# A change to a kernel

A Trainium2 kernel in raw Bass. Each change is traced through the code before it is run; then its result is given, and at the end why.

## The inputs

From the reference program:

~~~python
kernel_name = 'mk_gnn_resnorm_d4_gnn_r16_0a25a1'
~~~

The reference program's inputs, by name, type and shape:

~~~text
x: float32 [3125, 256]
src: int32 [53125]
dst: int32 [53125]
edge_type_3: int32 [53125]
edge_type_8: int32 [53125]
edge_weight: float32 [53125]
node_type_4: int32 [3125]
L0_gnn_W: float32 [256, 256]
L0_gnn_M: float32 [256, 256]
L1_gnn_W0: float32 [256, 256]
L1_gnn_al0: float32 [4, 64]
L1_gnn_ar0: float32 [4, 64]
L1_gnn_b0: float32 [256]
L1_gnn_W1: float32 [256, 256]
L1_gnn_al1: float32 [4, 64]
L1_gnn_ar1: float32 [4, 64]
L1_gnn_b1: float32 [256]
L2_gnn_W_Q: float32 [3, 4, 8, 32, 32]
L2_gnn_W_K: float32 [3, 4, 8, 32, 32]
L2_gnn_W_V: float32 [3, 4, 8, 32, 32]
L2_gnn_W_E: float32 [3, 3, 8, 32, 32]
L2_gnn_mu: float32 [3, 8, 3]
L2_gnn_Wo: float32 [3, 256, 256]
L2_gnn_bo: float32 [3, 256]
L2_gnn_ln1_g: float32 [3, 256]
L2_gnn_ln1_b: float32 [3, 256]
L2_gnn_ln2_g: float32 [3, 256]
L2_gnn_ln2_b: float32 [3, 256]
L2_gnn_w1: float32 [3, 256, 1024]
L2_gnn_b1: float32 [3, 1024]
L2_gnn_w2: float32 [3, 1024, 256]
L2_gnn_b2: float32 [3, 256]
L2_gnn_out_g: float32 [256]
L2_gnn_out_b: float32 [256]
L3_gnn_weight: float32 [8, 8192]
~~~

## The kernel

This version passes the check below. Parts that the changes do not touch are left out, as marked.

~~~python
from collections import namedtuple
from contextlib import ExitStack, contextmanager
import numpy as np
import concourse.bass as bass
from concourse import mybir
F32 = mybir.dt.float32
BF16 = mybir.dt.bfloat16
I32 = mybir.dt.int32
ALU = mybir.AluOpType
ACT = mybir.ActivationFunctionType
AX = mybir.AxisListType
P = 128
# ... lines 13 to 25 left out
PAIRS = (E + 255 * T) // 256
PAIRS += -PAIRS % 8
CH = 2 * PAIRS
BODY = 8
CHS = (E + (P - 1) * T) // P
# ... lines 31 to 33 left out
NW = CH // WC
NWS = -(-CHS // WC)
# ... lines 36 to 47 left out
Lay = namedtuple("Lay", "nw pair tile lo lo_row pen link")
# ... lines 49 to 57 left out
    def wait(self, at=None):
# ... lines 59 to 74 left out
def build(nc, io):
    out = io["out"]
    rec = nc.dram_tensor("rec", ((CHS + 2) * P, REC), F32, kind="Internal").ap()
    tab_y = nc.dram_tensor("tab_y", ((T + 1) * P, D), F32, kind="Internal").ap()
    tab_z = nc.dram_tensor("tab_z", (NP, W8), F32, kind="Internal").ap()
    tab_kv = nc.dram_tensor("tab_kv", (3 * NP, D + W8), F32, kind="Internal").ap()
    keep_x = nc.dram_tensor("keep_x", (P, T * D), F32, kind="Internal").ap()
    keep_h = nc.dram_tensor("keep_h", (P, T * D), F32, kind="Internal").ap()
    keep_i8 = nc.dram_tensor("keep_i8", (P, CHS), I32, kind="Internal").ap()
    keep_w = nc.dram_tensor("keep_w", (P, CHS), F32, kind="Internal").ap()
    keep_lo = nc.dram_tensor("keep_lo", (P, CHS), F32, kind="Internal").ap()
    keep_ts = nc.dram_tensor("keep_ts", (1, CHS), I32, kind="Internal").ap()
    lo_row_s = nc.dram_tensor("lo_row_s", (1, CHS * P), BF16, kind="Internal").ap()
    keep_lp = nc.dram_tensor("keep_lp", (P, CH), F32, kind="Internal").ap()
    keep_tp = nc.dram_tensor("keep_tp", (1, PAIRS), I32, kind="Internal").ap()
    keep_pen = nc.dram_tensor("keep_pen", (P, NW * (P + 1)), BF16, kind="Internal").ap()
    keep_link = nc.dram_tensor("keep_link", (P, NW * 2 * LH), BF16, kind="Internal").ap()
    lo_row_p = nc.dram_tensor("lo_row_p", (1, CH * P), BF16, kind="Internal").ap()
    tab_h = nc.dram_tensor("tab_h", (8 * NP, D), F32, kind="Internal").ap()
# ... lines 94 to 153 left out
    with ExitStack() as sorting:
# ... lines 155 to 278 left out
        with stage() as s:
# ... lines 280 to 324 left out
            py = s.ps("py", [P, 512])
# ... lines 326 to 334 left out
            with nc.Block() as blk:
# ... lines 336 to 471 left out
                def _(e):
                    L = Link(e, s_v)
                    nc.vector.memset(ty_i[:, :], 0).then_inc(s_tz, 1)
                    B = Link(e, s_vp)
                    nc.vector.tensor_reduce(tot[:, :], pref[:, :, 1:EJ + 1], AX.X, ALU.add).then_inc(s_tp, 1)
                    B.do(nc.vector.memset(zero[:, :], 0.0))
                    B.do(nc.vector.memset(send[:, 0:1], 0.0))
                    e.wait_ge(s_mp, 1)
                    B.step(nc.vector.tensor_scalar(chunks_i[:, :], pty[:, T:2 * T], float(P - 1), None, ALU.add))
                    B.step(nc.vector.tensor_scalar(chunks_i[:, :], chunks_i[:, :], 7, None, ALU.logical_shift_right))
                    B.step(nc.vector.tensor_copy(chunks[:, :], chunks_i[:, :]))
                    B.step(nc.vector.tensor_tensor_scan(send[:, 1:T + 1], zero[:, :], chunks[:, :], 0.0, ALU.add, ALU.add))
                    B.step(nc.vector.scalar_tensor_tensor(base[:, :], send[:, 0:T], float(P), pty[:, 0:T], ALU.mult, ALU.add))
                    for t in range(T):
                        B.do(nc.vector.tensor_tensor_scan(pref[:, t, 1:EJ], pref[:, t, 1:EJ], pref[:, t, 1:EJ],
                                                          base[:, t:t + 1], ALU.add, ALU.max))
                    B.do(nc.vector.tensor_copy(pref[:, :, 0], base[:, :]))
                    B.wait()
                    e.sem_inc(s_pr, 1)
                    e.wait_ge(s_tri, 4)
                    for u in range(NSORT):
# ... lines 493 to 495 left out
                        if u == 0:
                            e.wait_ge(s_up, 4)
                            B.do(nc.vector.tensor_tensor(own[:, 0, :], send[0:T, 1:T + 1], ident[0:T, 0:T], ALU.mult))
                            B.do(nc.vector.tensor_copy(qp_f[:, :], q_i[:, 0:PAIRS]))
                            B.step(nc.vector.tensor_copy(q_f[:, :], q_i[:, :]))
                            B.step(nc.vector.tensor_reduce(ends[:, 0:1], own[:, 0, :], AX.X, ALU.add))
                            nc.vector.tensor_scalar(q_f[:, :], q_f[:, :], ends[:, 0:1], None, ALU.is_ge).then_inc(s_qt, 1)
                        if u == 2:
                            e.wait_ge(s_qm, 1)
                            nc.vector.tensor_scalar(tiles_s[:, :], pty[0:1, 0:CHS], float(T - 1), None, ALU.min).then_inc(s_ts, 1)
                            B.step(nc.vector.tensor_scalar(pairs_i[:, :], chunks[:, :], 1.0, None, ALU.add))
                            B.step(nc.vector.tensor_scalar(pairs_i[:, :], pairs_i[:, :], 1, None, ALU.logical_shift_right))
                            B.step(nc.vector.tensor_copy(pairs[:, :], pairs_i[:, :]))
                            B.do(nc.vector.scalar_tensor_tensor(odd[:, :], pairs[:, :], 2.0, chunks[:, :], ALU.mult, ALU.subtract))
                            B.step(nc.vector.tensor_tensor_scan(pend[:, :], zero[:, :], pairs[:, :], 0.0, ALU.add, ALU.add))
                            B.step(nc.vector.tensor_tensor(own[:, 1, :], pend[0:T, :], ident[0:T, 0:T], ALU.mult))
                            B.step(nc.vector.tensor_reduce(ends[:, 1:2], own[:, 1, :], AX.X, ALU.add))
                            nc.vector.tensor_scalar(qp_f[:, :], qp_f[:, :], ends[:, 1:2], None, ALU.is_ge).then_inc(s_qp, 1)
                        if u == 4:
                            e.wait_ge(s_qn, 1)
                            nc.vector.tensor_scalar(tiles_p[:, :], ptp[0:1, 0:PAIRS], float(T - 1), None, ALU.min).then_inc(s_ts, 1)
                            for g in range(LG):
                                B.do(nc.vector.tensor_scalar(at[:, 0, g:g + 1], part_c[:, :], float(g * P), None, ALU.add))
                            B.wait()
                            B.do(nc.vector.tensor_scalar(at[:, 1, :], at[:, 0, :], 0.5, None, ALU.mult))
                            B.step(nc.vector.tensor_scalar(at[:, 2, :], at[:, 0, :], 1.0, 0.5, ALU.add, ALU.mult))
                        if u == 5:
                            for g in range(LG):
                                B.do(nc.vector.scalar_tensor_tensor(below[:, g, :], pend[:, :], at[:, 1, g:g + 1], odd[:, :],
                                                                    ALU.is_le, ALU.mult, accum_out=less[:, 0, g:g + 1]))
                                B.do(nc.vector.scalar_tensor_tensor(below[:, LG + g, :], pend[:, :], at[:, 2, g:g + 1], odd[:, :],
                                                                    ALU.is_equal, ALU.mult, accum_out=less[:, 1, g:g + 1]))
                            B.wait()
                            B.step(nc.vector.scalar_tensor_tensor(less[:, 1, :], less[:, 1, :], float(CH), less[:, 0, :],
                                                                  ALU.mult, ALU.subtract))
                            B.step(nc.vector.tensor_tensor(less[:, 1, :], less[:, 1, :], at[:, 0, :], ALU.add))
                            B.step(nc.vector.tensor_scalar(map_i[:, :], less[:, 1, :], float(CHS), None, ALU.min))
                        if u == 1:
                            e.wait_ge(s_ti, 32)
                            nc.vector.tensor_copy(ty_r[:, :], ty_i[:, :]).then_inc(s_tr, 1)
                        if u == 3:
                            e.wait_ge(s_tt, 1)
                            for t in range(NT):
                                L.do(nc.vector.tensor_scalar(masks[:, :, t], pty[:, 0:T], float(t), None, ALU.is_equal))
                        if last:
                            L.step(nc.vector.memset(drow[:, u % 2, SORT_J - 1, LASTCOL:EP], -1))
                        e.wait_ge(s_d[u % 2], u // 2 * 16 + 16)
                        for k in range(SORT_J):
                            L.do(nc.vector.scalar_tensor_tensor(eq[:, k, :], drow[:, u % 2, k, :], dcol[:, k:k + 1], tri[:, :],
                                                                ALU.is_equal, ALU.mult, accum_out=same[:, k:k + 1]))
                        e.wait_ge(s_l, u + 1)
                        L.step(nc.vector.tensor_tensor(sel[:, :, :], pl[:, 0:SORT_J * T].rearrange("p (j t) -> p j t", t=T),
                                                       oh_hi[:, j0:j0 + SORT_J, :], ALU.mult))
                        L.step(nc.vector.tensor_reduce(spos[:, :], sel[:, :, :], AX.X, ALU.add))
                        e.sem_inc(s_f, 1)
                        if last:
                            L.step(nc.vector.tensor_tensor(spos[:, SORT_J - 1:SORT_J], spos[:, SORT_J - 1:SORT_J], beyond[:, :],
                                                           ALU.add))
                        nc.vector.tensor_tensor(slot[:, j0:j0 + SORT_J], spos[:, :], same[:, :], ALU.add).then_inc(s_r, 1)
                    e.wait_ge(s_r, NSORT)
                @blk.gpsimd
                def _(e):
                    nc.gpsimd.memset(upper[:, :], 1.0).then_inc(s_up, 1)
                    nc.gpsimd.memset(ones[:, :], 1.0).then_inc(s_up, 1)
                    nc.gpsimd.iota(q_i[:, :], pattern=[[1, CHS]], base=0, channel_multiplier=0).then_inc(s_up, 1)
                    e.wait_ge(s_up, 3)
                    nc.gpsimd.affine_select(out=upper[:, :], in_=upper[:, :], compare_op=ALU.is_gt, fill=0.0,
                                            base=0, pattern=[[1, P]], channel_multiplier=-1).then_inc(s_up, 1)
                    nc.gpsimd.memset(tri[:, :], 1.0).then_inc(s_tri, 1)
                    e.wait_ge(s_tri, 1)
                    nc.gpsimd.affine_select(out=tri[:, :], in_=tri[:, :], compare_op=ALU.is_gt, fill=0.0, base=0,
                                            pattern=[[-1, EP]], channel_multiplier=1).then_inc(s_tri, 1)
                    nc.gpsimd.memset(beyond[:, :], 0.0).then_inc(s_tri, 1)
                    e.wait_ge(s_tri, 3)
                    nc.gpsimd.affine_select(out=beyond[:, :], in_=beyond[:, :], compare_op=ALU.is_gt, fill=float((CHS + 1) * P),
                                            base=LASTCOL, pattern=[[0, 1]], channel_multiplier=-1).then_inc(s_tri, 1)
                    for u in range(NSORT):
                        e.wait_ge(s_r, u + 1)
                        e.sem_inc(s_go, 1)
                        for j in range(u * SORT_J, (u + 1) * SORT_J):
                            nc.gpsimd.indirect_dma_start(
                                out=rec, out_offset=bass.IndirectOffsetOnAxis(ap=slot[:, j:j + 1], axis=0),
                                in_=R[:, j, :], in_offset=None).then_inc(s_out, 16)
                    e.wait_ge(s_out, 16 * EJ)
    acc = keep("acc", [P, T, W8])
    mine = keep("mine", [P, HD // 2, 2])
    one_r = keep("one_r", [1, P])
    neg_r = keep("neg_r", [1, HD])
    one_c = keep("one_c", [P, 1])
    neg_i = keep("neg_i", [P, P])
    def tables(es, pair):
        nw, n, steps_ = (NW, CH, PAIRS) if pair else (NWS, CHS, CHS)
        own = lambda name, shape, dt=F32: es.enter_context(nc.sbuf_tensor(nc.make_name(name, True), shape, dt))
        return Lay(nw, pair, own("tile_", [1, steps_], I32), own("lo_", [P, n]), lo_row_p if pair else lo_row_s,
                   own("pen", [P, nw, P + 1], BF16), own("link", [P, nw, 2 * LH], BF16))
    def tiles_at(engine, table, i, n):
        _, vals = nc.values_load_multi_w_load_instructions(
            table[0:1, bass.ds(i, n)], engines=[engine], min_val=0, max_val=T - 1,
            skip_runtime_bounds_check_because="they come from a minimum with T - 1")
        return vals
    def order(text):
        return [(x[0], int(x[1:] or 0)) for x in text.split()]
    ORDER_V_DOTS = order("s0 W0 P6 s1 R0 W1 P7 s2 t D1 s3 A0 R1 W2 D2 s4 A1 W3 D3 A2 s5 R2 A3 s6 A4 s7 R3 A5")
# ... lines 599 to 604 stand in the diff
        order_v = ORDER_V_DOTS if dots else ORDER_V_SUMS
        order_t = ORDER_T_DOTS if dots else ORDER_T_SUMS
        RW, LOB = 4, 3
        NQ, UC = WC // 4, 2 if lay.pair else 1
        NU, NB = WC // UC, 3 if dots else 5
        QU, HU = NU // NQ, NU // 2
        NEAR = WC - 4
        NP, NS = (2 * NQ, NU) if dots else (2, NQ)
        US = NU // NS
        quads = lambda w: NQ if lay.pair or w < nw - 1 else NQ // 2
        count = lambda w: QU * quads(w)
        units = lambda p: range(p * NU // 8, (p + 1) * NU // 8)
        with stage() as s:
            if dots:
                ring = s.sb("ring", [P, NEAR, (RW + 1) * W8])
                far = H[:, :, :].rearrange("p t d -> p (t d)")[:, 0:(WC - NEAR) * (RW + 1) * W8].rearrange("p (c x) -> p c x", c=WC - NEAR)
                def span(w, c0, c1, a, b):
                    o = w % RW * W8
                    if c1 <= NEAR:
                        return ring[:, c0:c1, o + a:o + b]
                    return far[:, c0 - NEAR:c1 - NEAR, o + a:o + b]
            else:
                ring = s.sb("ring", [P, RW, WC, row])
                def span(w, c0, c1, a, b):
                    return ring[:, w % RW, c0:c1, a:b]
            def one(w, c, a, b):
                return span(w, c, c + 1, a, b).rearrange("p c x -> p (c x)")
            oh = scratch[:, 0:2 * WC * P].rearrange("p (b c n) -> p b c n", b=2, c=WC)
            if dots:
                prod = scratch[:, 2 * WC * P:2 * WC * P + 2 * 4 * D].rearrange("p (k c d) -> p k c d", k=2, c=4)
            tail = scratch[:, scratch.shape[1] - 3 * P:]
            FR, S1 = tail[:, 0:2 * P], tail[:, 2 * P:3 * P]
            F, R = FR[:, 0:P], FR[:, P:2 * P]
            oht = s.sb("oht", [P, LOB, NHALF], BF16)
            scw = s.sb("scw", [P, 2, HD, WC])
            inF, inR, outF, outR = (s.sb(n, [P, 2, LH]) for n in ("inF", "inR", "outF", "outR"))
            colF, colR = (s.sb(n, [P, 32]) for n in ("colF", "colR"))
            dg = s.sb("dg", [P, 2])
            G = s.sb("G", [P, HD // 2, 2])
            gr = s.sb("gr", [1, HD])
            facs = s.sb("facs", [P, 2, HD])
            if plus is not None:
                bb = s.sb("bb", [P, D])
                s_bb = s.sem("bb")
            pq = [s.ps(f"pq{k}", [P, 512]) for k in range(3 if dots else 1)]
            pp = [s.ps(f"pp{k}", [P, 512]) for k in range(NB)]
            pc = s.ps("pc", [P, 512])
            px = s.ps("px", [P, 512])
            sc_t, ex_t = pc[:, 0:P], px[:, 2 * P:3 * P]
            ratio_row, fac = pc[0:1, 3 * P:3 * P + HD], pc[:, 3 * P + HD:3 * P + 2 * HD]
            (s_go, s_oh, s_ev, s_q, s_mul, s_red, s_T1, s_Gm, s_eg, s_T5, s_fac, s_fc, s_ex, s_m, s_pp,
             s_acc, s_d, s_ma, s_ab, s_ac, s_max) = (s.sem(n) for n in (
                 "go", "oh", "ev", "q", "mul", "red", "T1", "Gm", "eg", "T5", "fac", "fc", "ex", "m", "pp",
                 "acc", "d", "ma", "ab", "ac", "max"))
            s_mp, s_df, s_gr = s.sem("mp"), s.sem("df"), s.sem("gr")
            s_g = [[s.sem(f"g{b}{q}") for q in range(NQ)] for b in range(RW)]
            s_lo = [s.sem(f"lo{k}") for k in range(LOB)]
            with nc.Block() as blk:
                @blk.sync
                def _(e):
                    if plus is not None:
                        e.dma_start(bb[:, :], plus[1].unsqueeze(0).to_broadcast([P, D])).then_inc(s_bb, 16)
                    for k in range(2 * nw - (NQ - quads(nw - 1)) // 2):
                        if k >= LOB:
                            e.wait_ge(s_q, NP // 2 * (k - LOB + 1))
                        e.dma_start(oht[:, k % LOB, :], lo_row[:, k * NHALF:(k + 1) * NHALF].to_broadcast([P, NHALF])
                                    ).then_inc(s_lo[k % LOB], 16)
                @blk.gpsimd
                def _(e):
                    for w in range(nw):
                        for q in range(quads(w)):
                            if dots and w >= RW - 1:
                                e.wait_ge(s_pp, (w + 3 - RW) * NU + QU * (q + 1))
                            elif w >= RW:
                                e.wait_ge(s_pp, (w + 2 - RW) * NS + q + 1)
                            if dots and w:
                                e.wait_ge(s_mul, 3 + (w - 1) * NP + 2 * q + 2)
                            if w >= (1 if dots else RW):
                                e.sem_inc(s_go, 1)
                            for c in range(4 * q, 4 * q + 4):
                                nc.gpsimd.indirect_dma_start(
                                    out=one(w, c, 0, row), out_offset=None, in_=table,
                                    in_offset=bass.IndirectOffsetOnAxis(ap=idx[:, w * WC + c:w * WC + c + 1], axis=0)
                                    ).then_inc(s_g[w % RW][q], 16)
                @blk.tensor
                def _(e):
                    e.sem_inc(s_pp, 2 * NS)
                    def tiles(w):
                        return tiles_at(mybir.EngineType.PE, lay.tile, w * NU, QU * quads(w))
                    def qhalf(w, tl, p):
                        k = w * NP + p
                        e.wait_ge(s_ev, 2 * w + p // 4 + 1)
                        e.wait_ge(s_mul, k + 1)
                        for c in range(2 * p, 2 * p + 2):
                            lhs = oht[:, (2 * w + p // 4) % LOB, (c % 8) * P:(c % 8 + 1) * P]
                            for r in range(3):
                                last = nc.tensor.matmul(pq[k % 3][:, (c % 2) * D:(c % 2 + 1) * D], lhs,
                                                        Qs[:, bass.ds(tl[p], 1), r, :].rearrange("p a d -> p (a d)"),
                                                        start=(r == 0), stop=(r == 2))
                        last.then_inc(s_q, 1)
                    def qrows(w, tl, q):
                        if dots:
                            qhalf(w, tl, 2 * q)
                            qhalf(w, tl, 2 * q + 1)
                            return
                        e.wait_ge(s_ev, 2 * w + q // 2 + 1)
                        if q == 0:
                            e.wait_ge(s_red, w + 2)
                        for c in range(4 * q, 4 * q + 4):
                            lhs = oht[:, (2 * w + q // 2) % LOB, (c % 8) * P:(c % 8 + 1) * P]
                            last = nc.tensor.matmul(pq[0][:, c * 3 * HD:(c + 1) * 3 * HD], lhs,
                                                    Qs[:, bass.ds(tl[c], 1), :, :].rearrange("p a r d -> p (a r d)"),
                                                    start=True, stop=True)
                        if q % 2:
                            last.then_inc(s_q, 1)
                    def T1(w):
                        if w:
                            e.wait_ge(s_fc, w)
                        e.wait_ge(s_red, ((w + 1) * NQ + 2) if dots else w + 3)
                        nc.tensor.transpose(sc_t, scw[:, w % 2, :, :].rearrange("p h c -> p (h c)"), ident[:, :]).then_inc(s_T1, 1)
                    def ratio(w):
                        e.wait_ge(s_df, w + 1)
                        nc.tensor.matmul(ratio_row, one_c[:, :], G[:, :, :].rearrange("p k h -> p (k h)"),
                                         start=True, stop=True).then_inc(s_Gm, 1)
                    def T5(w):
                        e.wait_ge(s_eg, w + 1)
                        last = nc.tensor.transpose(ex_t, S1, ident[:, :])
                        if dots:
                            last.then_inc(s_T5, 1)
                    def factor(w):
                        e.wait_ge(s_gr, w + 1)
                        e.wait_ge(s_oh, 2 * w + 1)
                        first_row = oh[0:1, w % 2, 0, :]
                        nc.tensor.matmul(fac, one_r[:, :], one_r[:, 0:HD], start=True, stop=False)
                        nc.tensor.matmul(fac, first_row, neg_r[:, :], start=False, stop=False)
                        nc.tensor.matmul(fac, first_row, gr[:, :], start=False, stop=True).then_inc(s_fac, 1)
                    def agg(w, n):
                        if n % HU == 0:
                            e.wait_ge(s_oh, 2 * w + n // HU + 1)
                        if n == 0:
                            e.wait_ge(s_ex, w + 1)
                        if dots and n == NU - 1:
                            e.wait_ge(s_mp, w + 1)
                        elif n % QU == 0:
                            e.wait_ge(s_m, w * NQ + n // QU + 1)
                        e.wait_ge(s_acc, w * NU + n + 1)
                        for c in range(UC):
                            last = nc.tensor.matmul(pp[(w * NU + n) % NB][:, 0:W8], oh[:, w % 2, UC * n + c, :], one(w, UC * n + c, 0, W8),
                                                    start=(c == 0), stop=(c == UC - 1))
                        if n % US == US - 1:
                            last.then_inc(s_pp, 1)
                    tl = tiles(0)
# ... lines 757 to 763 stand in the diff
                                qrows(r, tl, p)
                            elif kind == "h" and 0 < r < nw:
                                qhalf(r, tl, p)
                            elif kind == "n" and r + 1 < nw:
                                qhalf(r + 1, tn, p)
                            elif kind == "G" and r >= 2:
                                for n in units(p):
                                    if n < count(r - 2):
                                        agg(r - 2, n)
                            elif kind == "C" and 0 < r <= nw:
                                {1: T1, 3: ratio, 4: T5, 5: factor}[p](r - 1)
                        tl = tn
                @blk.scalar
                def _(e):
                    def columns(k):
                        e.wait_ge(s_lo[k % LOB], 16 * (k // LOB + 1))
                        nc.scalar.activation(oht[:, k % LOB, :], oht[:, k % LOB, :], ACT.Abs, scale=-1.0, bias=part_c[:, :]
                                             ).then_inc(s_ac, 1)
                        e.wait_ge(s_ac, k + 1)
                        nc.scalar.activation(oht[:, k % LOB, :], oht[:, k % LOB, :], ACT.Relu, scale=-1.0, bias=1.0
                                             ).then_inc(s_ev, 1)
                    def rows(w, h):
                        e.wait_ge(s_pp, w * NS + NS // 2 * (h + 1))
                        for c in range(8 * h, 8 * h + 8):
                            last = nc.scalar.activation(oh[:, w % 2, c, :], iota_row[:, :], ACT.Abs, scale=-1.0,
                                                        bias=lo_s[:, w * WC + c:w * WC + c + 1])
                        last.then_inc(s_ab, 1)
                        e.wait_ge(s_ab, 2 * w + h + 1)
                        half = oh[:, w % 2, 8 * h:8 * h + 8, :]
                        nc.scalar.activation(half, half, ACT.Relu, scale=-1.0, bias=1.0).then_inc(s_oh, 1)
                    def own_share(w):
                        e.wait_ge(s_ex, w + 1)
                        for c in (WC - 2, WC - 1):
                            for h in range(HD):
                                v = one(w, c, h * HW, (h + 1) * HW)
                                last = nc.scalar.activation(v, v, ACT.Copy, scale=one(w, c, D + h, D + h + 1))
                        last.then_inc(s_mp, 1)
                    def weights(w):
                        e.wait_ge(s_df, w + 1)
                        nc.scalar.activation(S1, S1, ACT.Exp).then_inc(s_eg, 1)
                        e.wait_ge(s_Gm, w + 1)
                        nc.scalar.activation(gr[:, :], ratio_row, ACT.Exp).then_inc(s_gr, 1)
                        ex = ex_t.rearrange("p (h c) -> p c h", h=HD)
                        if dots:
                            e.wait_ge(s_T5, w + 1)
                            nc.scalar.copy(span(w, 0, NEAR, D, W8), ex[:, 0:NEAR, :])
                            nc.scalar.copy(span(w, NEAR, WC, D, W8), ex[:, NEAR:WC, :]).then_inc(s_ex, 1)
                        else:
                            e.wait_ge(s_fac, w + 1)
                            nc.scalar.copy(span(w, 0, WC, D, W8), ex).then_inc(s_ex, 1)
                            nc.scalar.copy(facs[:, w % 2, :], fac).then_inc(s_fc, 1)
                    def factors(w):
                        e.wait_ge(s_fac, w + 1)
                        nc.scalar.copy(facs[:, w % 2, :], fac).then_inc(s_fc, 1)
                    columns(0)
                    columns(1)
                    for r in range(nw + 2):
                        if 0 < r <= nw:
                            rows(r - 1, 0)
                        if dots and r >= 2:
                            factors(r - 2)
                        if r + 1 < nw:
                            columns(2 * r + 2)
                        if dots and r >= 2:
                            own_share(r - 2)
                        if r + 1 < nw and quads(r + 1) == NQ:
                            columns(2 * r + 3)
                        if 0 < r <= nw and quads(r - 1) == NQ:
                            rows(r - 1, 1)
                        if 0 < r <= nw:
                            weights(r - 1)
                @blk.vector
                def _(e):
                    C, M = Link(e, s_d), Link(e, s_ma)
                    e.sem_inc(s_mul, 3 if dots else 2)
                    e.sem_inc(s_red, 2)
                    e.sem_inc(s_acc, NB)
                    C.do(nc.vector.memset(inF[:, :, :], -BIG))
                    C.do(nc.vector.memset(inR[:, :, :], -BIG))
                    C.wait()
# ... lines 844 to 853 left out
                                                pq[k % 3][:, :].rearrange("p (c d) -> p c d", c=2), ALU.mult).then_inc(s_mul, 1)
                    def red(w, q):
                        e.wait_ge(s_mul, 3 + w * NP + 2 * q + 2)
                        nc.vector.tensor_reduce(scw[:, w % 2, :, 4 * q:4 * q + 4].rearrange("p h c -> p c h"),
                                                prod[:, q % 2, :, :].rearrange("p c (h x) -> p c h x", h=HD),
                                                AX.X, ALU.add).then_inc(s_red, 1)
                    def leaky(w):
                        for q in range(quads(w)):
                            e.wait_ge(s_g[w % RW][q], 64 * (w // RW + 1))
                        e.wait_ge(s_q, 2 * w + quads(w) // 2)
                        sc = scw[:, w % 2, :, :]
                        nc.vector.tensor_reduce(sc, pq[0][:, 0:3 * P].rearrange("p (c r h) -> p h c r", r=3, h=HD), AX.X, ALU.add
                                                ).then_inc(s_mul, 1)
                        e.wait_ge(s_mul, 2 * w + 3)
                        nc.vector.tensor_tensor(sc, span(w, 0, WC, at_k, at_k + HD).rearrange("p c h -> p h c"), sc, ALU.add
                                                ).then_inc(s_mul, 1)
                        e.wait_ge(s_mul, 2 * w + 4)
                        nc.vector.scalar_tensor_tensor(sc, sc, 0.2, sc, ALU.mult, ALU.max).then_inc(s_red, 1)
                    def residual(t):
                        if t == 0:
                            e.wait_ge(s_bb, 16)
                        nc.vector.tensor_tensor(H[:, t, :], plus[0][:, t, :], bb[:, :], ALU.add)
                    def D1(w):
                        C.base, C.n = c_base + w * c_per, 0
                        e.wait_ge(s_T1, w + 1)
                        C.do(nc.vector.tensor_tensor_scan(F, pen[:, w, 0:P], sc_t, -BIG, ALU.add, ALU.max))
                        C.do(nc.vector.tensor_tensor_scan(R[:, ::-1], pen[:, w, 1:P + 1][:, ::-1], sc_t[:, ::-1], -BIG,
                                                          ALU.add, ALU.max))
                    def D2(w):
                        C.wait()
                        C.do(nc.vector.transpose(at_c(inF, 2), two(FR[:, P - 1:P + 31])))
                        C.do(nc.vector.transpose(at_c(inR, 2), two(FR[:, P:P + 32])))
                        C.wait(3)
                        C.do(nc.vector.tensor_tensor_scan(flat(outF[:, :, :]), link[:, w, :], flat(inF[:, :, :]), -BIG,
                                                          ALU.add, ALU.max))
                        C.wait(4)
                        C.do(nc.vector.tensor_tensor_scan(flat(outR[:, :, :])[:, ::-1], link[:, w, :][:, ::-1],
                                                          flat(inR[:, :, :])[:, ::-1], -BIG, ALU.add, ALU.max))
                        C.wait(5)
                        C.do(nc.vector.transpose(two(colF[:, :]), at_c(outF, 1)))
                        C.wait(6)
                        C.do(nc.vector.transpose(two(colR[:, :]), at_c(outR, 3)))
                        C.do(nc.vector.tensor_copy(inF[:, :, 0], outF[:, :, 2 * WC]))
                        C.wait(7)
                        C.do(nc.vector.tensor_tensor_scan(F, pen[:, w, 0:P], sc_t, colF[:, 0:1], ALU.add, ALU.max))
                        C.do(nc.vector.tensor_tensor(dg[:, :], outF[:, :, 1], outR[:, :, 2], ALU.subtract))
                    def D3(w):
                        C.wait(10)
                        nc.vector.tensor_tensor_scan(R[:, ::-1], pen[:, w, 1:P + 1][:, ::-1], F[:, ::-1], colR[:, 0:1],
                                                     ALU.add, ALU.max).then_inc(s_max, 1)
                        C.wait(11)
                        nc.vector.scalar_tensor_tensor(G[:, :, :], bc(dg[:, :], 1, HD // 2), 0.0, mine[:, :, :], ALU.min, ALU.mult
                                                       )
                        e.wait_ge(s_max, w + 1)
                        nc.vector.tensor_tensor(S1, sc_t, R, ALU.subtract).then_inc(s_df, 1)
                        assert C.n == c_per, C.n
                    def rescale(w, tl):
                        M.base, M.n = w * m_per, 0
                        e.wait_ge(s_fc, w + 1)
                        e.wait_ge(s_acc, w * NU + NB)
                        fac = facs[:, w % 2, :]
                        a = acc[:, bass.ds(tl[0], 1), :].rearrange("p a d -> p (a d)")
                        av = a[:, 0:D].rearrange("p (h x) -> p h x", h=heads)
                        M.do(nc.vector.tensor_tensor(av, av, bc(fac[:, 0:heads], 2, D // heads), ALU.mult))
                        M.do(nc.vector.tensor_tensor(a[:, D:W8], a[:, D:W8], fac, ALU.mult))
                        assert M.n == m_per
                    def weigh(w, c0, c1):
                        if c0 == 0:
                            e.wait_ge(s_ex, w + 1)
                        v = span(w, c0, c1, 0, D).rearrange("p c (h x) -> p c h x", h=heads)
                        ex = ex_t.rearrange("p (h c) -> p c h", h=HD)[:, c0:c1, 0:heads]
                        return nc.vector.tensor_tensor(v, v, bc(ex, 3, D // heads), ALU.mult)
                    def add(w, tl, p):
                        if p == 0:
                            M.wait()
                        e.wait_ge(s_pp, (w + 2) * NS + p // US + 1)
                        e.wait_ge(s_acc, w * NU + (p + NB))
                        a = acc[:, bass.ds(tl[p], 1), :].rearrange("p a d -> p (a d)")
                        nc.vector.tensor_tensor(a, a, pp[(w * NU + p) % NB][:, 0:W8], ALU.add).then_inc(s_acc, 1)
                    def tiles(w):
# ... lines 934 to 940 stand in the diff
                                red(r, p)
                            elif kind == "L" and r < nw:
                                leaky(r)
                            elif kind == "B" and r < T:
                                residual(r)
                            elif kind == "D" and 0 < r <= nw:
                                (D1, D2, D3)[p - 1](r - 1)
                            elif kind == "W" and b >= 0 and p < quads(b):
                                weigh(b, 4 * p, 4 * p + (2 if dots and p == NQ - 1 else 4)).then_inc(s_m, 1)
                            elif kind == "P" and b >= 1:
                                add(b - 1, tl, p)
                            elif kind == "t" and b >= 0:
                                tl = tiles(b)
                                rescale(b, tl)
                            elif kind == "A" and b >= 0 and p < count(b):
                                add(b, tl, p)
                    for kind, p in order_v:
                        if kind == "P" and p < count(nw - 1):
                            add(nw - 1, tl, p)
                    e.wait_ge(s_acc, (nw - 1) * NU + count(nw - 1) + NB)
    RB = 4
    BP = BODY // 2
    def sum_edges(idx, table, lo_s, tile_, w_s=None, sort=None):
        with stage() as s:
            ring = s.sb("ring", [P, RB, BP, 2, D])
            oh = s.sb("oh", [P, RB, BODY, P])
            ab = s.sb("ab", [P, 2, BODY, P], BF16)
            pp = [s.ps(f"pp{k}", [P, 512]) for k in range(2 * BP)]
            s_oh, s_p, s_v, s_ab, s_rl, s_go = (s.sem(n) for n in ("oh", "p", "v", "ab", "rl", "go"))
            if sort:
                rt = s.sb("rt", [P, LG, P * REC])
                rtp = oh[:, :, :, :].rearrange("p b c e -> p b (c e)")
                dsth = rt[:, :, :].rearrange("p g e -> p (g e)")[:, 0:NW * HD * WC].rearrange("p (w h c) -> p w h c", h=HD, c=WC)
                dstc = s.sb("dstc", [P, NWS * WC])
                idx8_c = s.sb("idx8_c", [P, CHS], I32)
                w_c = s.sb("w_c", [P, CHS])
                dstp = s.sb("dstp", [P, CH])
                lop = s.sb("lop", [P, CH])
                pen_p = s.sb("pen_p", [P, NW, P + 1], BF16)
                link_p = s.sb("link_p", [P, NW, 2 * LH], BF16)
                change = s.sb("change", [P, P])
                lastd = s.sb("lastd", [1, NWS * WC])
                lastp = s.sb("lastp", [1, CH])
                conn = s.sb("conn", [1, CH])
                single = s.sb("single", [1, CH])
                row_l = s.sb("row_l", [1, NW, 2, LH], BF16)
                ones_r = s.sb("ones_r", [1, P], BF16)
                lo_b = s.sb("lo_b", [P, LG, P], BF16)
                lo_bp = s.sb("lo_bp", [P, LG, P], BF16)
                (s_in, s_ip, s_t, s_tp, s_w, s_gr, s_pv, s_y, s_yp, s_r, s_l, s_b, s_lo, s_lop, s_src, s_los, s_h, s_ld, s_lp, s_kt,
                 s_pn, s_x, s_xp) = (s.sem(n) for n in (
                     "in", "ip", "t", "tp", "w", "gr", "pv", "y", "yp", "r", "l", "b", "lo", "lop", "src", "los", "h", "ld", "lp", "kt",
                     "pn", "x", "xp"))
                bank_s, bank_p = -(-NWS // 4), -(-NW // 4)
                LW = 7
                part_s, part_p = -(-NWS // LW), -(-NW // LW)
                cut = (LG - 1) * P
                field = lambda r_, g, n, f: r_[0:n, g, :].rearrange("p (e f) -> p f e", f=REC)[:, f, :]
                assert bank_s < len(pp) and bank_p <= len(pp)
            s_g = [[s.sem(f"g{b}{k}") for k in range(BP)] for b in range(RB)]
            def bodies(e, n, fn):
                for u in range(n):
                    fn(u, u % RB, u // RB)
            with nc.Block() as blk:
                if sort:
                    @blk.sync
                    def _(e):
                        e.dma_start(rt[:, 0:LG - 1, :], rec[0:cut * P, :].rearrange("(g p e) f -> p g (e f)", g=LG - 1, p=P)
                                    ).then_inc(s_in, 16)
                        e.dma_start(rt[0:LNS[-1], LG - 1, :], rec[cut * P:CHS * P, :].rearrange("(p e) f -> p (e f)", e=P)
                                    ).then_inc(s_in, 16)
                        e.dma_start(tile_[:, :], keep_ts).then_inc(s_kt, 16)
                        e.wait_ge(s_lo, 1)
                        e.dma_start(lo_row_s[:, 0:cut * P].rearrange("o (g p e) -> p (o g) e", g=LG - 1, p=P), lo_b[:, 0:LG - 1, :]
                                    ).then_inc(s_r, 16)
                        e.dma_start(lo_row_s[:, cut * P:CHS * P].rearrange("o (p e) -> (o p) e", e=P), lo_b[0:LNS[-1], LG - 1, :]
                                    ).then_inc(s_r, 16)
                        e.wait_ge(s_y, 1)
                        e.dma_start(lastd[:, :], dstc[P - 1:P, :]).then_inc(s_ld, 16)
                        e.dma_start(keep_i8, idx8_c[:, :]).then_inc(s_r, 16)
# ... lines 1021 to 1054 left out
                def _(e):
                    if sort:
# ... lines 1057 to 1081 left out
                        for nw, parts, at in ((NWS, part_s, 0), (NW, part_p, part_s)):
                            e.wait_ge(s_l, 2 if at else 1)
                            for k in range(parts):
                                n = min(LW, nw - LW * k)
# ... lines 1086 to 1136 left out
                def _(e):
                    if sort:
                        pen, link = sort.pen, sort.link
                        L = Link(e, s_w)
                        for a, nw in ((pen, NWS), (pen_p, NW)):
# ... lines 1142 to 1170 left out
                        def breaks(a, nw, k, at):
                            n = min(4, nw - 4 * k)
# ... lines 1173 to 1178 left out
                        def rows(nw):
                            for k in range(2):
                                at = row_l[:, 0:nw, k, 1:LH - 1].rearrange("o w (c two) -> o w c two", two=2)
                                for n, v in ((0, conn), (1, single)):
                                    L.do(nc.vector.tensor_scalar(at[:, :, :, n], v[:, 0:nw * WC].rearrange("o (w c) -> o w c", c=WC), -BIG,
# ... lines 1184 to 1186 left out
                        def spread(a, nw, parts, at):
                            for k in range(parts):
                                n = min(LW, nw - LW * k)
# ... lines 1190 to 1368 left out
    NE, HW = 3, D // HD
    KW = (2 + NE) * HW
    HALFS = range(2)
    NR = 8
    FB = 4 * D // P
    HBANKS = [range(0, 3), range(3, 6), range(6, 8)]
    def dense_stage(l, nxt, Qs=None, idx8_i=None, w_s=None, lay=None, lo_s=None, tile_=None):
        front, end = l is not None, nxt is None
        with stage() as s:
# ... lines 1378 to 1429 left out
            else:
                NHS = 5
                W3 = s.sb("W3", [P, 2, NR, HW])
# ... lines 1433 to 1449 left out
            with nc.Block() as blk:
                @blk.sync
                def _(e):
# ... lines 1453 to 1488 left out
                    else:
# ... lines 1490 to 1494 left out
                        for c in range(4):
                            for h in HALFS:
                                a = io["L3_gnn_weight"].rearrange("r (b i o) -> b i r o", b=HD, i=HW)[4 * h + c]
                                e.dma_start(W3[c * HW:(c + 1) * HW, h, :, :], a).then_inc(s_w3, 16)
# ... lines 1499 to 1570 left out
                def _(e):
                    def A(t):
# ... lines 1573 to 1575 left out
                        elif t >= 1:
# ... lines 1577 to 1580 left out
                    def B(t):
# ... lines 1582 to 1586 left out
                        elif t >= 1:
# ... lines 1588 to 1592 left out
                    def C(t):
# ... lines 1594 to 1596 left out
                        elif ok(t + 2):
# ... lines 1598 to 1647 left out
                    def FX(t):
# ... lines 1649 to 1651 left out
                        elif ok(t + 5):
# ... lines 1653 to 1658 left out
                    def GX(t):
# ... lines 1660 to 1665 left out
                        for h in HALFS:
                            for c in range(4):
                                g = slice(c * HW, (c + 1) * HW)
                                last = nc.tensor.matmul(p3[c][:, h * D:(h + 1) * D], xx[g, t % 2, h * P:(h + 1) * P],
                                                        W3[g, h, :, :].rearrange("p r x -> p (r x)"), start=True, stop=True)
                                if h:
                                    last.then_inc(s_g3, 1)
                    for u in steps_:
# ... lines 1674 to 1686 left out
                        if front:
# ... lines 1688 to 1693 left out
                            if ok(u - 1):
                                B(u - 1)
# ... lines 1696 to 2042 left out
def kernel(**inputs):
# ... lines 2044 to 2047 left out
    for name in _INS:
        a = np.ascontiguousarray(inputs[name])
        arrays[f"in_{name}"] = a
        io[name] = nc.dram_tensor(f"in_{name}", a.shape, mybir.dt.from_np(a.dtype), kind="ExternalInput").ap()
    io["out"] = nc.dram_tensor("out_0", (N, D), F32, kind="ExternalOutput").ap()
# ... lines 2053 to 2055 left out
~~~

## The check

Each version is built for the chip and then run in the instruction-level simulator with its race detector on. The run must end, and the outputs must be finite and agree with the reference within bounds. A version can fail by a data race, a semaphore race, a deadlock, NaN or inf, wrong values, a read of memory that it has not written, or a refusal by the build. The simulator fills memory that was never written with NaN and refuses most reads of bytes that still belong to an earlier tile.

## Change 1, to the kernel above

~~~diff
--- before.py
+++ after.py
@@ -599,6 +599,10 @@
     ORDER_V_SUMS = order("W0 P12 P13 W1 P14 P15 W2 t D1 A0 A1 D2 A2 W3 A3 D3 A4 A5 B A6 A7 A8 A9 A10 A11 L")
     ORDER_T_DOTS = order("l G0 C1 h3 G1 h4 G2 h5 h6 G3 h7 G4 C3 C4 G5 C5 n0 G6 n1 G7 n2")
     ORDER_T_SUMS = order("l G0 C1 G1 Q0 Q1 G2 Q2 Q3 G3 G4 C3 G5 C4 C5 G6 G7")
+    LAST_V_DOTS = order("D1 W0 P6 P7 D2 W1 t W2 W3 D3 A0 A1 A2 A3 A4 A5")
+    LAST_V_SUMS = order("D1 W0 P12 P13 D2 W1 P14 P15 W2 W3 t D3 A0 A1 A2 A3 A4 A5 A6 A7 A8 A9 A10 A11")
+    SOON_V_SUMS = order("W0 P12 P13 W1 P14 P15 W2 t D1 A0 A1 D2 A2 W3 A3 D3 L A4 A5 B A6 A7 A8 A9 A10 A11")
+    LAST_T = order("C1 G0 G1 C3 C4 C5 G2 G3 G4 G5 G6 G7")
     def attend(Qs, heads, row, at_k, idx, table, scratch, lay, plus=None):
         dots = heads == HD
         nw, pen, link, lo_s, lo_row = lay.nw, lay.pen, lay.link, lay.lo, lay.lo_row
@@ -757,7 +761,7 @@
                     for q in range(NQ):
                         qrows(0, tl, q)
                     for r in range(nw + 2):
-                        for kind, p in order_t:
+                        for kind, p in (LAST_T if r == nw else order_t):
                             if kind == "l" and r + 1 < nw:
                                 tn = tiles(r + 1)
                             elif kind == "Q" and 0 < r < nw and p < quads(r):
@@ -934,7 +938,13 @@
                         return tiles_at(mybir.EngineType.DVE, lay.tile, w * NU, QU * quads(w))
                     for r in range(nw + 2):
                         b = r - 2
-                        for kind, p in order_v:
+                        if r == nw:
+                            now = LAST_V_DOTS if dots else LAST_V_SUMS
+                        elif r == nw - 1 and not dots:
+                            now = SOON_V_SUMS
+                        else:
+                            now = order_v
+                        for kind, p in now:
                             if kind == "s" and r < nw:
                                 dot(r, p)
                             elif kind == "R" and r < nw:
~~~

### Trace

1. Hunks.
 - Hunk 1 adds four order lists. No buffer or shape changes.
 - Hunk 2 makes the tensor queue use `LAST_T` in round r == nw. This moves T1, ratio, T5 and factor (banks `pc`, `px`) relative to `agg` (banks `pp`), and touches `s_T1`, `s_Gm`, `s_T5`, `s_fac`, `s_pp`.
 - Hunk 3 makes the vector queue use `LAST_V_DOTS` or `LAST_V_SUMS` at r == nw and `SOON_V_SUMS` at r == nw-1. It touches `FR`, `S1`, `G`, `acc`, `scw`, `H` and `s_df`, `s_m`, `s_acc`, `s_red`.

2. Constants. `pq[0][:, 0:3 * P]` read as c, r=3, h with HD=8 gives WC=16 and NQ=4. Dots (pair): NU=8, QU=2, NS=8, US=1, NB=3. Sums: NU=16, QU=4, NS=4, US=4, NB=5. `units(p)` is one unit in dots, two in sums. Let v = nw-2.

3. Are any operations lost at r == nw?
 - Old vector work: s, R and L need r < nw, so they were already inert. Dots D1-D3, W0-W3, P6, P7, t and A0-A5 are all present. Sums P12-P15, A0-A11, W, t and D are present, but B is absent.
 - On the tensor side, l, Q, h and n are inert at r == nw. C1, C3, C4, C5 and G0-G7 are present.
 - `SOON_V_SUMS` is a permutation of `ORDER_V_SUMS`: B, L and A0-A11 are all there.

4. Does the missing B drop `residual(nw)`? That happens only if nw < T for the sums layer.
 - T and E stand in omitted lines. Printed constraints: the input x, float32 [3125, 256], gives D=256, W8=264. `far` takes 4*5*264 = 5280 floats of `H` per partition, so T >= 21. `assert bank_s < len(pp)` gives NWS <= 28. The passing code covers residuals only up to r = nw+1, so T <= nw+2.
 - CHS is about E/128 + T. With 16 edges per node CHS is about 17T and nw about 1.06T, so nw >= T; 15 per node gives about nw = T. A miss needs T to be nw+1 or nw+2. This trace does not settle it; it remains a residual risk.

5. Does T1 first in round nw hang in dots? T1(nw-1) waits `s_fc` >= nw-1 and `s_red` >= nw*4+2.
 - The reds of window nw-1 are in vector round nw-1, before its A5.
 - `s_fc` comes from `factors(nw-2)` on scalar in round nw, behind `rows(nw-1, 0)`, which waits `s_pp` >= (nw-1)*8+4. The start is 16, so this needs agg(nw-3, 3), from tensor round nw-1.
 - `factors(nw-2)` needs factor(nw-2), C5 of tensor round nw-1. Nothing needs G0 of round nw, so no cycle.

6. T1 in sums: `s_fc` >= nw-1 comes from `weights(nw-2)` in scalar round nw-1. `s_red` >= nw+2 comes from `leaky(nw-1)`, vector round nw-1. Both precede round nw.

7. Round nw in dots after T1.
 - Vector D1 passes on `s_T1`; W0 passes on `s_ex` >= v+1 from scalar round nw-1. P6 and P7 need agg(nw-3, 6) and agg(nw-3, 7), which are from round nw-1.
 - G0 needs `s_m` >= 4v+1 (W0) and `s_acc` >= 8v+1; with start 3 that is add(v-1, 5), already done. G1 needs add(v-1, 6), P6. Both come before D3.
 - D2, W1, t, W2, W3 and D3 depend on nothing later than these: `rescale` waits `s_fc` >= v+1 (step 5) and `s_acc` >= 8v+3, all earlier adds, P7 included.
 - C3 then gets `s_df`. Scalar reaches `weights(nw-1)` past `rows(nw-1, 1)`, which needs `s_pp` >= 8nw, i.e. all of agg(nw-3). `own_share(v)` needs `s_ex`, already given.
 - C4 gets `s_eg`; C5 gets `s_gr`. A0 and A1 are met by G0 and G1; A2 waits for G2 after C5, but scalar does not need A2. G7 needs `s_mp` >= v+1, already issued by scalar before `weights(nw-1)`.

8. Round nw in sums. G1 runs agg(v, 2) and agg(v, 3), the latter waiting `s_acc` >= 16v+4, or add(v-1, 14) with start 5. P14 is before D3 and waits only for agg(v-1, 15). Scalar `weights(nw-1)` waits `s_fac`, reached through C3, C4, C5 with no G between. G2 to G7 follow: agg(v, 15) needs add(v, 10), and A10 needs quarter three, agg(v, 11). No cycle.

9. `SOON_V_SUMS`: L before A4. `leaky(nw-1)` waits for `s_q` from Q1, since `quads(nw-1)` is 2. With Q2 and Q3 skipped by `p < quads(r)`, the tensor queue has G0, C1, G1, Q0, Q1, G2. G2 runs agg(nw-3, 5), needing add(nw-3, 0), and A0 stands before L. Gathers for nw-1 need only `s_pp` >= (nw-3)*4+q+1, which with start 8 means agg of window nw-5. D3 before L lets C3 go. A4 needs agg n=7 in G3, independent of L. L writes `scw[(nw-1)%2]`, last read by T1(nw-3); D1 has observed the later T1(nw-2). The early L closes.

10. Does T1 overwrite live PSUM? `fac` of v shares `pc`, and its scalar reader is covered by `s_fc` >= w. `sc_t` of v was last read by the S1 subtraction, whose `s_df` preceded ratio(v) on PE. The Trainium skill's PSUM page makes any two-engine overlap in a bank and quadrant an error. While D1-D3 read `pc`, PE runs only G0 and G1 in `pp`, and C3 waits `s_df`; scalar finished with `pc` before T1. Closed.

11. Does T5(nw-1) overwrite `ex_t` while `weigh(v)` reads it? T5 waits `s_eg`, which follows `s_df`. W0-W3 all precede D3 in both LAST lists and in SOON. VectorE is strict FIFO, and D3's increment is attached to its last instruction. The scalar copies of `ex_t` for v preceded it on that engine. Closed.

12. Same-engine hazards from early D1. D1 writes F and R; D3(v) read R for S1. D1's `s_T1` wait chains back through PE to ratio(v), which waited for that `s_df`. D2 begins with `C.wait()`, so the scan results are waited for despite W0 and P6/P12 between. D1 resets only C, while `rescale` resets M, so the D1/t swap cannot mix counts; c_per and m_per are unchanged.

13. Tile registers: P uses `tl` of b-1 and A uses `tl` of b. Every new list has all P before t and all A after t. PE at r == nw needs no `tn`. `rescale` follows the last P through its `s_acc` wait, and A0 has `M.wait()`. In round nw+1 the old lists run add(v, 6..7) or add(v, 12..15), then window nw-1, matching the A entries of round nw.

14. Weighing. The riskiest new access is T1 into `pc` ahead of the aggregation, closed by `e.wait_ge(s_fc, w)`. Next is `ex_t`, closed by W3 before D3. The open point is the dropped B: it gives wrong values or an unwritten read only if T exceeds nw in the sums layer, which the bounds make unlikely. The forecast is a pass.

Verdict before the run: it passes the check (chance of passing: 87 in 100).

### Result

The version passed the check. It also gave the right result on a Trainium2 chip.

## Why change 1 passed

A near version failed with a data race:

~~~text
PsumBankConflict: PSUM bank conflict (core 0): PE WRITE(px_14277) and the earlier DVE READ(px_14277) both use PSUM bank 7, partitions 0-31, and nothing orders them: the earlier instruction is DVE instruction #2370 and engine PE is only synchronized with DVE instructions through #2369.
Prior Instruction I-28579 : DVE TensorTensor out=[dt.float32@ring_14255_set+11616:[[16896, 128], [264, 4], [1, 256]]] in=[dt.float32@ring_14255_set+11616:[[16896, 128], [264, 4], [1, 256]], dt.float32@px_14277_set+268:[[512, 128], [1, 4], [16, 4], [0, 64]]] op=AluOpType.mult  update:S[m_14291]++1
[cut]
~~~

From that version to this one:

~~~diff
--- before.py
+++ after.py
@@ -600,8 +600,8 @@
     ORDER_T_DOTS = order("l G0 C1 h3 G1 h4 G2 h5 h6 G3 h7 G4 C3 C4 G5 C5 n0 G6 n1 G7 n2")
     ORDER_T_SUMS = order("l G0 C1 G1 Q0 Q1 G2 Q2 Q3 G3 G4 C3 G5 C4 C5 G6 G7")
-    LAST_V_DOTS = order("D1 W0 D2 P6 W1 D3 P7 t W2 A0 A1 W3 A2 A3 A4 A5")
-    LAST_V_SUMS = order("D1 W0 D2 P12 P13 W1 D3 P14 P15 t W2 A0 A1 A2 W3 A3 A4 A5 B A6 A7 A8 A9 A10 A11")
+    LAST_V_DOTS = order("D1 W0 P6 P7 D2 W1 t W2 W3 D3 A0 A1 A2 A3 A4 A5")
+    LAST_V_SUMS = order("D1 W0 P12 P13 D2 W1 P14 P15 W2 W3 t D3 A0 A1 A2 A3 A4 A5 A6 A7 A8 A9 A10 A11")
     SOON_V_SUMS = order("W0 P12 P13 W1 P14 P15 W2 t D1 A0 A1 D2 A2 W3 A3 D3 L A4 A5 B A6 A7 A8 A9 A10 A11")
-    LAST_T = order("C1 G0 G1 G2 C3 G3 C4 C5 G4 G5 G6 G7")
+    LAST_T = order("C1 G0 G1 C3 C4 C5 G2 G3 G4 G5 G6 G7")
     def attend(Qs, heads, row, at_k, idx, table, scratch, lay, plus=None):
         dots = heads == HD
~~~

The tightest place is bank `px`. `T5(nw-1)` transposes into `ex_t` while `weigh(nw-2)` may still read it. `T5` waits only on `s_eg`. That follows `s_df`, incremented by the last instruction of D3. In `LAST_T` only G0 and G1 stand before C4, and their `s_m` wait covers W0 alone. The order therefore holds if W1, W2 and W3 stand before D3 on the vector queue. `LAST_V_SUMS` has `W2 W3 t D3` and `LAST_V_DOTS` has `W2 W3 D3`. VectorE is strict FIFO (the Trainium skill), so `s_df` covers W3.

The near version put D3 before W2 and W3. Its message shows a read at `px_14277_set+268`, which is 2·128 + 12, with four columns and four heads: W3 of the sums path. PE was synchronized only through #2369, one instruction before W3. That is likely A2, since agg(v,7) in G3 waits for `s_acc` of 16v+8, which A2 supplies. `C4` then came before G4 and G6, whose `s_m` waits would have covered W2 and W3. The PE instruction is cut off of the message, but the tensor queue of `attend` is printed whole and T5 is its only write to `px`.

The base order at r == nw also had `W3 A3 D3` (sums) and `W3 D3` (dots), which protected it. The skill's PSUM page makes a PE write against a VectorE read in one bank and quadrant an error. The near version on a chip: not run.

The trace in hindsight. The forecast was right. Step 11 decided it, naming W0-W3 before D3, strict FIFO and the increment on D3's last instruction. Step 14 ranked T1 into `pc` first and this `ex_t` reuse second, while the near version broke at `ex_t`. The recounted thresholds agree: `s_acc` 16v+4 is add(v-1,14), and `s_pp` 8nw is all of agg(nw-3). Step 4 rested on left-out T and E and a guessed edge count. The pass makes a skipped `residual(nw)` unlikely, so T is likely at most nw. The deadlock doubts of steps 5 to 9 are settled for this run.

To carry over. When a per-engine order list is rearranged, check for each PSUM bank rewritten by PE that every earlier vector read of it still stands before the vector instruction whose increment leads to that rewrite, since waits placed in other list entries may no longer come before it.
